# A change to a kernel

A Trainium2 kernel in raw Bass. Each change is traced through the code before it is run; then its result is given, and at the end why.

## The inputs

The reference program's inputs, by name, type and shape:

~~~text
x: float32 [2, 1024, 256]
cond_1024: float32 [2, 256]
L0_cond_gate_w: float32 [768, 4]
L0_cond_gate_b: float32 [4]
L0_cond_time_w: float32 [256, 8]
L0_cond_time_b: float32 [8]
L0_cond_ew1: float32 [4, 256, 1024]
L0_cond_eb1: float32 [4, 1024]
L0_cond_ew2: float32 [4, 1024, 256]
L0_cond_eb2: float32 [4, 256]
L0_cond_sw1: float32 [256, 1024]
L0_cond_sb1: float32 [1024]
L0_cond_sw2: float32 [1024, 256]
L0_cond_sb2: float32 [256]
L1_cond_W_z: float32 [256, 256]
L1_cond_U_z: float32 [256, 256]
L1_cond_C_z: float32 [256, 256]
L1_cond_b_z: float32 [256]
L1_cond_W_r: float32 [256, 256]
L1_cond_U_r: float32 [256, 256]
L1_cond_C_r: float32 [256, 256]
L1_cond_b_r: float32 [256]
L1_cond_W: float32 [256, 256]
L1_cond_U: float32 [256, 256]
L1_cond_C: float32 [256, 256]
L1_cond_b: float32 [256]
~~~

## The kernel

This version passes the check below. Parts that the changes do not touch are left out, as marked.

~~~python
from contextlib import ExitStack
import numpy as np
import concourse.bass as bass
from concourse import mybir
ALU = mybir.AluOpType
ACT = mybir.ActivationFunctionType
AX = mybir.AxisListType
F32 = mybir.dt.float32
F16 = mybir.dt.float16
BF16 = mybir.dt.bfloat16
I32 = mybir.dt.int32
P = 128
GATES = 3
R, Z, C = range(GATES)
GAIN = 2.0 ** 12
FP16_MAX = 65504.0
TOKENS = 64
STEPS = 16
TILES_HELD = 12
FIRST_LAG = 10
LAG = 3
RANK = 512
FILL = 40
H_FILL = 20
IDLE_FILL = (256, 512)
def moe_gru_kernel(nc, x, cond, gate_w, gate_b, time_w, time_b, ew1, eb1, ew2, eb2, sw1, sb1, sw2, sb2,
                   w_z, u_z, c_z, b_z, w_r, u_r, c_r, b_r, w_h, u_h, c_h, b_h, branch_mask, out):
    B, T, D = x.shape
    E, _, H = ew1.shape
    BR = E + 1
    KC = D // P
    CT = TOKENS
    CH = T // CT
    COLS = CT * B
    REGION = KC * COLS
    HT = H // P
    SC = STEPS * B
    ST = KC * B
    BODIES = CT // STEPS
    XT = T // P
    THIRD = T // 3
# ... lines 42 to 46 left out
    MASKED = {1: (THIRD, 2 * THIRD), 2: (0, THIRD)}
    def token_ranges(c, e):
        lo, hi = MASKED.get(e, (0, 0))
        cuts = sorted({0, CT, *(min(max(v - c * CT, 0), CT) for v in (lo, hi))})
        return [(a, b, not lo <= c * CT + a < hi) for a, b in zip(cuts, cuts[1:])]
    FIRST_BRANCHES = [e for e in (0, 1, 3, 4, 2) if any(on for *_, on in token_ranges(0, e))]
    TILES = [[(e, j) for e in (FIRST_BRANCHES if c == 0 else range(BR)) for j in range(HT)] for c in range(CH)]
    TILE0 = [sum(map(len, TILES[:c])) for c in range(CH + 1)]
    SCALED = {}
    for c in range(CH):
        n_scaled = 0 if c < 2 else SCALED[TILE0[c] - 1]
        for i, (e, j) in enumerate(TILES[c]):
            n_scaled += e < E
            SCALED[TILE0[c] + i] = n_scaled
    UP, DOWN, BIAS, TURN, PROJECT = "up", "down", "bias", "turn", "project"
    SIDE = {(t, w): [] for t in range(CT) for w in range(2)}
    TURNS = [(t, 1) for t in range(1, CT, STEPS)]
    for slot in TURNS:
        SIDE[slot].append((TURN, 0, 0))
    units = []
    for i in range(BR * HT + LAG):
        if i < BR * HT:
            units += [(UP, i, 0), (UP, i, 1)]
        if i == LAG:
            units += [(BIAS, 0, 0), (BIAS, 0, 1)]
        if i >= LAG:
            units += [(DOWN, i - LAG, 0), (DOWN, i - LAG, 1)]
    for t in range(CT):
        for w in range(2):
            while units and len(SIDE[t, w]) < 1 + w:
                SIDE[t, w].append(units.pop(0))
                DOWN_STEP = t
    assert not units
    GELU_STEP = {}
    for (t, w), some in SIDE.items():
        for kind, i, k in some:
            if kind == UP and k == 1:
                GELU_STEP.setdefault(t + w, []).append(i)
    RESIDUAL_STEP = DOWN_STEP + 1
    projections = {w: [(g, m, k) for g in ((C,), (R, Z))[w] for m in range(KC) for k in range(KC)] for w in range(2)}
    for t in range(RESIDUAL_STEP + 1, CT):
        for w in range(2):
            while projections[w] and len(SIDE[t, w]) < 1 + w:
                SIDE[t, w].append((PROJECT, *projections[w].pop(0)))
    assert not any(projections.values())
    SEEDS = {(24, 0): (C, 0), (26, 0): (C, 1), (24, 1): (R, 0), (26, 1): (R, 1), (28, 1): (Z, 0), (30, 1): (Z, 1)}
    ROW_B1, ROW_BG, ROW_COND = 0, BR * HT, BR * HT + GATES * KC
    ROWS = ROW_COND + B * KC
    ctx = ExitStack()
    with ctx:
        def sb(name, shape, dt=F32):
            return ctx.enter_context(nc.sbuf_tensor(name, shape, dt))
        def pb(name):
            return ctx.enter_context(nc.psum_tensor(name, [P, RANK], F32))
        def sem(name):
            return ctx.enter_context(nc.semaphore(name))
# ... lines 103 to 105 left out
        nothing = sb("nothing", [P, B])
# ... lines 107 to 115 left out
        wx = sb("wx", [P, GATES, KC, D])
        uf = sb("uf", [P, GATES, KC, D])
        cf = sb("cf", [P, GATES, KC, D])
        u_high = sb("u_high", [P, GATES, KC, D], F16)
        u_mid = sb("u_mid", [P, GATES, KC, D], F16)
# ... lines 121 to 124 left out
        ident16 = sb("ident16", [P, P], BF16)
        ones = sb("ones", [P, P])
        gate_w_sb = sb("gate_w_sb", [P, 3, KC, E])
        time_w_sb = sb("time_w_sb", [P, KC, 2 * E])
        bias_row = sb("bias_row", [1, 3 * E])
        umax = sb("umax", [P, 1])
        uall = sb("uall", [P, 1])
        w_scale = sb("w_scale", [P, 1])
        h_unscale = sb("h_unscale", [P, 1])
        half_s = sb("half_s", [P, ST])
        seg_part = sb("seg_part", [P, KC * B, 8])
        agg = sb("agg", [P, 3, KC, B])
# ... lines 137 to 139 left out
        logit = sb("logit", [B, E])
        small = sb("small", [B, 8])
        score = sb("score", [B, E])
        above = sb("above", [B, E, E])
        equal = sb("equal", [B, E, E])
        before = sb("before", [B, E, E])
# ... lines 146 to 148 left out
        keep_warm = sb("keep_warm", [P, RANK], BF16)
# ... lines 150 to 162 left out
        up_ps = [pb("up0_ps"), pb("up1_ps")]
        y_ps = pb("y_ps")
# ... lines 165 to 170 left out
        gain = lambda g: 2.0 * GAIN if g == C else GAIN
# ... lines 172 to 175 left out
        u_in_sem = sem("u_in_sem")
        wx_in = sem("wx_in")
        cond_mats_in = sem("cond_mats_in")
# ... lines 179 to 188 left out
        umax_local = sem("umax_local")
        umax_shared = sem("umax_shared")
        w_scale_made = sem("w_scale_made")
        u_chain = sem("u_chain")
        u_split = sem("u_split")
        wx_scaled = sem("wx_scaled")
        gbias_summed = sem("gbias_summed")
# ... lines 196 to 198 left out
        agg_made = sem("agg_made")
        logits_made = sem("logits_made")
        logits_shifted = sem("logits_shifted")
        exp_made = sem("exp_made")
# ... lines 203 to 207 left out
        up_done = sem("up_done")
        gelu_done = sem("gelu_done")
# ... lines 210 to 222 left out
        PARTS_STEP = 4
        P_HIGH, P_LOW, H_HIGH, H_LOW = 1, 2, 3, 4
        BLEND_STEP = 3
        block = ctx.enter_context(nc.Block())
        def scale_tile(engine, c, n, e, done):
            some = token_ranges(c, e)
            for a, b, on in some:
                cols = hidden[:, n % TILES_HELD, a * B:b * B].rearrange("p (t b) -> p t b", b=B)
                w = (expert_w[:, e, :] if on else nothing[:, :]).unsqueeze(1).broadcast_to([P, b - a, B])
                ins = engine.tensor_tensor(cols, cols, w, ALU.mult)
            ins.then_inc(done, 1)
        @block.sync
        def _(sp):
# ... lines 236 to 240 left out
            def load_mats(to, some, done):
                for g in range(GATES):
                    sp.dma_start(to[:, g, :, :], some[g].rearrange("(k p) n -> p k n", p=P)).then_inc(done, 16)
            def load_up(e):
                w1 = ew1[e, :, :] if e < E else sw1
                sp.dma_start(up_w[:, e, :, :], w1.rearrange("(k p) n -> p k n", p=P)).then_inc(up_in[e], 16)
            def load_down(e):
                w2 = ew2[e, :, :] if e < E else sw2
                sp.dma_start(down_w[:, e, :, :], w2.rearrange("(j p) n -> p j n", p=P)).then_inc(down_in[e], 16)
# ... lines 250 to 260 left out
            for e in range(BR):
                if e not in first:
                    load_up(e)
                    load_down(e)
            for n in range(CH * BODIES):
                sp.wait_ge(turned_copied, n + 1)
                for b in range(B):
                    sp.dma_start(out[b, n * STEPS:(n + 1) * STEPS, :], out_rows[b:SC:B, n % 2, :]
                                 ).then_inc(out_written[n % 2], 16)
            for i in range(2):
                sp.wait_ge(out_written[i], CH * BODIES // 2 * B * 16)
        @block.gpsimd
        def _(pool):
            pool.memset(ones[:, :], 1.0).then_inc(ident_made, 1)
            pool.memset(ident[:, :], 0.0).then_inc(pool_chain, 1)
            pool.wait_ge(pool_chain, 1)
            pool.affine_select(out=ident[:, :], in_=ident[:, :], compare_op=ALU.not_equal, fill=1.0,
                               base=0, pattern=[[-1, P]], channel_multiplier=1).then_inc(ident_made, 1)
            pool.wait_ge(ident_made, 2)
            pool.tensor_copy(ident16[:, :], ident[:, :]).then_inc(ident_made, 1)
            pool.wait_ge(umax_local, 1)
            pool.partition_all_reduce(uall[:, :], umax[:, :], P,
                                      bass.bass_isa.ReduceOp.max).then_inc(umax_shared, 1)
            pool.wait_ge(w_scale_made, 1)
            flat = lambda w: w[:, :, :, :].rearrange("p g k n -> p (g k n)")
            pool.tensor_scalar(flat(uf), flat(uf), w_scale[:, :], FP16_MAX, ALU.mult, ALU.min).then_inc(u_chain, 1)
            pool.wait_ge(u_chain, 1)
            pool.tensor_scalar(flat(uf), flat(uf), -FP16_MAX, None, ALU.max).then_inc(u_chain, 1)
            pool.wait_ge(u_chain, 2)
            pool.tensor_copy(flat(u_high), flat(uf)).then_inc(u_chain, 1)
            pool.wait_ge(u_chain, 3)
            pool.tensor_tensor(flat(u_mid), flat(uf), flat(u_high), ALU.subtract).then_inc(u_split, 1)
            pool.wait_ge(wx_in, 16 * GATES)
            for g in range(GATES):
                w = wx[:, g, :, :].rearrange("p k n -> p (k n)")
                pool.tensor_scalar(w, w, gain(g), None, ALU.mult).then_inc(wx_scaled, 1)
            pool.wait_ge(expert_w_made, 1)
            for c in range(1, CH):
                for i, (e, _) in enumerate(TILES[c]):
                    n = TILE0[c] + i
                    if e < E:
                        pool.wait_ge(gelu_done, n + 1)
                        scale_tile(pool, c, n, e, scaled)
        @block.scalar
        def _(act):
            act.dma_start(small_rows[ROW_B1:ROW_B1 + E * HT, :],
                          eb1.rearrange("e (t p) -> (e t) p", p=P)).then_inc(small_in, 16)
            act.dma_start(small_rows[ROW_B1 + E * HT:ROW_B1 + BR * HT, :],
                          sb1.rearrange("(t p) -> t p", p=P)).then_inc(small_in, 16)
            for g in range(GATES):
                act.dma_start(small_rows[ROW_BG + g * KC:ROW_BG + (g + 1) * KC, :],
                              b_in[g].rearrange("(k p) -> k p", p=P)).then_inc(small_in, 16)
            act.dma_start(small_rows[ROW_COND:ROW_COND + B * KC, :],
                          cond.rearrange("b (k p) -> (b k) p", p=P)).then_inc(small_in, 16)
            act.dma_start(gate_w_sb[:, :, :, :], gate_w.rearrange("(s k p) n -> p s k n", p=P, k=KC)).then_inc(gate_in, 16)
            act.dma_start(time_w_sb[:, :, :], time_w.rearrange("(k p) n -> p k n", p=P)).then_inc(gate_in, 16)
            act.dma_start(bias_row[:, 0:2 * E], time_b.rearrange("(a n) -> a n", a=1)).then_inc(gate_in, 16)
            act.dma_start(bias_row[:, 2 * E:3 * E], gate_b.rearrange("(a n) -> a n", a=1)).then_inc(gate_in, 16)
            act.dma_start(bias2_rows[0:E, :], eb2).then_inc(gate_in, 16)
            act.dma_start(bias2_rows[E:BR, :], sb2.rearrange("(a n) -> a n", a=1)).then_inc(gate_in, 16)
            act.dma_start(mask_rows[:, :], branch_mask).then_inc(gate_in, 16)
            for i in range(XT):
                act.wait_ge(x_turned, i + 1)
                act.activation(feat[:, :, i * P * B:(i + 1) * P * B].rearrange("p k (t b) -> p k b t", b=B),
                               turn_ps[i % 2][:, :].rearrange("p (k b t) -> p k b t", k=KC, b=B),
                               ACT.Copy).then_inc(x_copied, 1)
                if i == 3:
                    act.wait_ge(cols_copied, 1)
                    act.activation(cond_tanh[:, :], small_cols[:, ROW_COND:ROW_COND + B * KC], ACT.Tanh,
                                   scale=0.5).then_inc(silu_tanh, 1)
            act.wait_ge(logits_shifted, 1)
            act.activation(score[:, :], logit[:, :], ACT.Exp).then_inc(exp_made, 1)
            def gelu(c, i):
                e, j = TILES[c][i]
                n = TILE0[c] + i
                if n >= TILES_HELD:
                    act.wait_ge(down_done, n - TILES_HELD + 1)
                act.wait_ge(up_done, n + 1)
                at = ROW_B1 + e * HT + j
                act.activation(hidden[:, n % TILES_HELD, :], up_ps[n % 2][:, 0:COLS], ACT.Gelu_apprx_tanh,
                               bias=small_cols[:, at:at + 1]).then_inc(gelu_done, 1)
            def gate_tanh(s, g):
                c, t = divmod(s, CT)
                act.wait_ge(preact, s * GATES + g + 1)
                act.activation((tanh_r, tanh_z, c_now)[g].rearrange("p (m b) -> p m b", b=B),
                               gate_v[g][:, c % 2, :, t, :], ACT.Tanh, scale=0.5 / GAIN).then_inc(act_done, 1)
            def copy_rows(n):
                act.wait_ge(turned, n + 1)
                if n >= 2:
                    act.wait_ge(out_written[n % 2], n // 2 * B * 16)
                act.activation(out_rows[:, n % 2, :], rows_ps, ACT.Copy).then_inc(turned_copied, 1)
            for i in range(len(TILES[0])):
                gelu(0, i)
            for s in range(T):
                c, t = divmod(s, CT)
                gate_tanh(s, R)
                gate_tanh(s, Z)
                gate_tanh(s, C)
                if c < CH - 1:
                    for i in GELU_STEP.get(t, ()):
                        gelu(c + 1, i)
                if t % STEPS == 2 and s >= STEPS:
                    act.wait_ge(blended, (s + 1) * BLEND_STEP + 2)
                    copy_rows(s // STEPS - 1)
            copy_rows(CH * BODIES - 1)
        @block.vector
        def _(dve):
            chain = [0]
            def link(ins):
                chain[0] += 1
                ins.then_inc(setup_chain, 1)
                dve.wait_ge(setup_chain, chain[0])
            dve.memset(keep_warm[:, :], 1.0).then_inc(warm_made, 1)
            dve.memset(before[:, :, :], 0.0)
            dve.memset(nothing[:, :], 0.0)
# ... lines 376 to 385 left out
            for q, (lo, hi) in enumerate(((0, 2 * P), (2 * P, THIRD), (THIRD, 4 * P), (4 * P, 2 * THIRD),
                                          (2 * THIRD, 6 * P), (6 * P, 7 * P), (7 * P, T))):
                if q == 2:
                    dve.wait_ge(rows_turned, 1)
                    dve.tensor_copy(small_cols[:, :], y_ps[:, 0:ROWS]).then_inc(cols_copied, 1)
                if q == 3:
                    dve.wait_ge(silu_tanh, 1)
                    link(dve.scalar_tensor_tensor(cond_silu[:, :], cond_tanh[:, :], 1.0,
                                                  small_cols[:, ROW_COND:ROW_COND + B * KC], ALU.add, ALU.mult))
                    dve.tensor_scalar(cond_silu[:, :], cond_silu[:, :], 0.5, None, ALU.mult).then_inc(silu_made, 1)
                dve.wait_ge(x_copied, -(-hi // P))
                last = dve.tensor_reduce(
# ... lines 398 to 408 left out
            dve.tensor_scalar(flat[:, 1:3, :], flat[:, 1:3, :], 1.0 / (T - THIRD), None,
                              ALU.mult).then_inc(agg_made, 1)
            dve.wait_ge(logits_made, 1)
            link(dve.tensor_copy(modul[:, :], y_ps[0:B, 64:64 + 2 * E]))
            link(dve.tensor_scalar(modul[:, 0:E], modul[:, 0:E], 1.0, None, ALU.add))
            link(dve.tensor_tensor(logit[:, :], y_ps[0:B, 64 + 2 * E:64 + 3 * E], modul[:, 0:E], ALU.mult))
            link(dve.tensor_tensor(logit[:, :], logit[:, :], modul[:, E:2 * E], ALU.add))
            link(dve.tensor_reduce(small[:, 0:1], logit[:, :], AX.X, ALU.max))
            dve.tensor_scalar(logit[:, :], logit[:, :], small[:, 0:1], None, ALU.subtract
                              ).then_inc(logits_shifted, 1)
            dve.wait_ge(exp_made, 1)
            link(dve.tensor_reduce(small[:, 1:2], score[:, :], AX.X, ALU.add))
            link(dve.reciprocal(small[:, 2:3], small[:, 1:2]))
            link(dve.tensor_scalar(score[:, :], score[:, :], small[:, 2:3], None, ALU.mult))
            s_j = score[:, :].unsqueeze(1).broadcast_to([B, E, E])
            s_e = score[:, :].unsqueeze(2).broadcast_to([B, E, E])
            dve.tensor_tensor(above[:, :, :], s_j, s_e, ALU.is_gt)
            link(dve.tensor_tensor(equal[:, :, :], s_j, s_e, ALU.is_equal))
            link(dve.tensor_tensor(equal[:, :, :], equal[:, :, :], before[:, :, :], ALU.mult))
            link(dve.tensor_tensor(above[:, :, :], above[:, :, :], equal[:, :, :], ALU.add))
            link(dve.tensor_reduce(rank[:, :], above[:, :, :], AX.X, ALU.add))
            link(dve.scalar_tensor_tensor(picked[:, 0:E], rank[:, :], 1.5, score[:, :], ALU.is_lt, ALU.mult))
            link(dve.tensor_reduce(small[:, 3:4], picked[:, 0:E], AX.X, ALU.add))
            link(dve.tensor_scalar(small[:, 3:4], small[:, 3:4], 1e-8, None, ALU.add))
            link(dve.reciprocal(small[:, 4:5], small[:, 3:4]))
            link(dve.tensor_scalar(picked[:, 0:E], picked[:, 0:E], small[:, 4:5], None, ALU.mult))
            dve.tensor_tensor(spread[:, :, :], picked[:, :].unsqueeze(2).broadcast_to([B, BR, B]),
                              ident[0:B, 0:B].unsqueeze(1).broadcast_to([B, BR, B]), ALU.mult
                              ).then_inc(spread_made, 1)
            dve.wait_ge(weights_shared, 1)
            dve.tensor_copy(branch_w[:, :], y_ps[0:BR, 16:16 + B])
            dve.tensor_copy(expert_w[:, :, :].rearrange("p e b -> p (e b)"), y_ps[:, 0:BR * B]
                            ).then_inc(expert_w_made, 1)
            dve.wait_ge(expert_w_made, 1)
            dve.wait_ge(gate_in, 16 * 7)
            def make_rows(lo, hi):
                return dve.tensor_tensor(
                    branch_rows[:, lo * B:hi * B].rearrange("e (t b) -> e t b", b=B),
                    mask_rows[:, lo:hi].unsqueeze(2).broadcast_to([BR, hi - lo, B]),
                    branch_w[:, :].unsqueeze(1).broadcast_to([BR, hi - lo, B]), ALU.mult)
            make_rows(0, CT).then_inc(rows_made, 1)
            def scale_first(lo, hi):
                for i in range(lo, hi):
                    e, _ = TILES[0][i]
                    if e < E:
                        dve.wait_ge(gelu_done, i + 1)
                        scale_tile(dve, 0, i, e, scaled_first)
            scale_first(0, 4)
            dve.wait_ge(u_in_sem, 16 * GATES)
            link(dve.tensor_reduce(umax[:, :], uf[:, :, :, :].rearrange("p g k n -> p (g k n)"), AX.X,
                                   ALU.max, apply_absolute_value=True))
            dve.tensor_scalar(umax[:, :], umax[:, :], 2.0 ** -100, None, ALU.max).then_inc(umax_local, 1)
            scale_first(4, 8)
            dve.wait_ge(gbias_summed, 1)
            gb = gate_ps[0][:, 0:GATES * KC * B].rearrange("p (g k b) -> p (g k) b", k=KC, b=B)
            bg = small_cols[:, ROW_BG:ROW_BG + GATES * KC].unsqueeze(2).broadcast_to([P, GATES * KC, B])
            link(dve.tensor_tensor(gate_bias[:, :, :, :].rearrange("p g k b -> p (g k) b"), gb, bg, ALU.add))
            dve.tensor_scalar(gate_bias[:, 0:C, :, :], gate_bias[:, 0:C, :, :], gain(R), None, ALU.mult)
            dve.tensor_scalar(gate_bias[:, C, :, :], gate_bias[:, C, :, :], gain(C), None, ALU.mult
                              ).then_inc(gbias_made, 1)
            dve.wait_ge(umax_shared, 1)
            link(dve.tensor_scalar(w_scale[:, :].bitcast(I32), uall[:, :].bitcast(I32), 0x7F800000, None,
                                   ALU.bitwise_and))
            link(dve.reciprocal(w_scale[:, :], w_scale[:, :]))
            link(dve.tensor_scalar(w_scale[:, :], w_scale[:, :], 2.0 ** 14, GAIN * 2.0 ** -6, ALU.mult, ALU.min))
            dve.tensor_scalar(w_scale[:, :], w_scale[:, :], GAIN * 2.0 ** -14, None, ALU.max).then_inc(w_scale_made, 1)
            dve.wait_ge(w_scale_made, 1)
            link(dve.reciprocal(half_s[:, 0:1], w_scale[:, :]))
            link(dve.tensor_scalar(half_s[:, 0:1], half_s[:, 0:1], 0.5 * GAIN, None, ALU.mult))
            dve.tensor_copy(half_s[:, 1:ST], half_s[:, 0:1].broadcast_to([P, ST - 1]))
            link(dve.tensor_scalar(h_unscale[:, :], w_scale[:, :], 1.0 / GAIN, None, ALU.mult))
            scale_first(8, 12)
            def seed(c, g, m):
                dve.tensor_copy(gate_v[g][:, c % 2, m, :, :],
                                gate_bias[:, g, m, :].unsqueeze(1).broadcast_to([P, CT, B])).then_inc(seeded, 1)
            dve.wait_ge(gbias_made, 1)
            dve.wait_ge(banks_marked, 1)
            for g in range(GATES):
                for m in range(KC):
                    seed(0, g, m)
                    scale_first(12 + 2 * (g * KC + m), 14 + 2 * (g * KC + m))
            dve.memset(cand, 0.0)
            make_rows(CT, T).then_inc(rows_made, 1)
            scale_first(24, len(TILES[0]))
            def residual(c, k):
                if k == 0:
                    dve.wait_ge(down_done, TILE0[c + 1])
                here = feat[:, k, c * COLS:(c + 1) * COLS]
                dve.tensor_tensor(here, y_ps[:, k * COLS:(k + 1) * COLS], here, ALU.add).then_inc(feat_ready, 1)
            for k in range(KC):
                residual(0, k)
            def side(c, t, window):
                if c == CH - 1:
                    return
                if (t, window) in SEEDS:
                    seed(c + 1, *SEEDS[t, window])
                if t == RESIDUAL_STEP:
                    residual(c + 1, window)
            sq = lambda ap: ap.rearrange("p (m b) -> p m b", b=B)
            for s in range(T):
                c, t = divmod(s, CT)
                parts = s * PARTS_STEP
                dve.wait_ge(act_done, s * GATES + R + 1)
                dve.wait_ge(part_ready, parts + H_HIGH)
                dve.scalar_tensor_tensor(p_cur[:, :, 0:B], sq(tanh_r), 1.0, sq(h_now), ALU.add, ALU.mult
                                         ).then_inc(part_ready, 1)
                dve.wait_ge(part_ready, parts + PARTS_STEP + P_HIGH)
                dve.tensor_tensor(p_low[:, :, 0:B], p_cur[:, :, 0:B], p_bits[:, :, 1:2 * B:2], ALU.subtract
                                  ).then_inc(part_ready, 1)
                dve.wait_ge(act_done, s * GATES + Z + 1)
                dve.wait_ge(blended, (s + 1) * BLEND_STEP)
                dve.scalar_tensor_tensor(blend_v[:, :, 0], tanh_z, 1.0, half_s[:, :], ALU.add, ALU.mult
# ... lines 521 to 523 left out
                side(c, t, 1)
                dve.wait_ge(act_done, s * GATES + C + 1)
                dve.wait_ge(blended, (s + 1) * BLEND_STEP + 2)
                dve.tensor_tensor_scan(h_cur[:, 0, :], cand, blend[:, :], 0.0, ALU.mult, ALU.add
                                       ).then_inc(part_ready, 1)
                dve.wait_ge(part_ready, parts + PARTS_STEP + H_HIGH)
                dve.tensor_tensor(h_low[:, 0, :], h_now, h_high, ALU.subtract).then_inc(part_ready, 1)
                dve.tensor_scalar(half_h[:, :], h_now, -0.5, None, ALU.mult).then_inc(blended, 1)
                body, row = divmod(s, STEPS)
                if row == 0 and body >= 2:
# ... lines 534 to 542 left out
        def _(pe):
            mm = pe.matmul
            pe.wait_ge(ident_made, 3)
            for i in range(XT):
# ... lines 547 to 556 left out
                if i == 1:
                    pe.wait_ge(small_in, 16 * (2 + GATES + 1))
                    pe.transpose(y_ps[:, 0:ROWS], small_rows[0:ROWS, :], ident[0:ROWS, 0:ROWS]).then_inc(rows_turned, 1)
            pe.wait_ge(gate_in, 16 * 7)
            pe.wait_ge(silu_made, 1)
            silu_v = cond_silu[:, :].rearrange("p (b k) -> p k b", k=KC)
            for k in range(KC):
                mm(y_ps[0:B, 64:64 + 2 * E], silu_v[:, k, :], time_w_sb[:, k, :], start=(k == 0), stop=False,
                   skip_group_check=True)
            mm(y_ps[0:B, 64:64 + 2 * E], ones[0:1, 0:B], bias_row[:, 0:2 * E], start=False, stop=True,
               skip_group_check=True)
            pe.wait_ge(cond_mats_in, 16 * GATES)
            cond_v = small_cols[:, ROW_COND:ROW_COND + B * KC].rearrange("p (b k) -> p k b", k=KC)
            def cond_part(g):
                for m in range(KC):
                    at = (g * KC + m) * B
                    for k in range(KC):
                        last = mm(gate_ps[0][:, at:at + B], cf[:, g, k, m * P:(m + 1) * P], cond_v[:, k, :],
                                  start=(g == 0 and m == 0 and k == 0), stop=(k == KC - 1),
                                  skip_group_check=True)
                return last
            cond_part(R)
            pe.wait_ge(agg_made, 1)
            for s in range(3):
                for k in range(KC):
                    mm(y_ps[0:B, 64 + 2 * E:64 + 3 * E], agg[:, s, k, :], gate_w_sb[:, s, k, :], start=False, stop=False,
                       skip_group_check=True)
            mm(y_ps[0:B, 64 + 2 * E:64 + 3 * E], ones[0:1, 0:B], bias_row[:, 2 * E:3 * E], start=False, stop=True,
               skip_group_check=True).then_inc(logits_made, 1)
            cond_part(Z)
            cond_part(C).then_inc(gbias_summed, 1)
            def up(c, i, k):
                e, j = TILES[c][i]
                n = TILE0[c] + i
                if k == 0:
                    if c <= 1 and j == 0:
                        pe.wait_ge(up_in[e], 16)
                    if n >= 2:
                        pe.wait_ge(gelu_done, n - 1)
                last = mm(up_ps[n % 2][:, 0:COLS], up_w[:, e, k, j * P:(j + 1) * P],
                          feat[:, k, c * COLS:(c + 1) * COLS], start=(k == 0), stop=(k == KC - 1),
                          skip_group_check=True)
                if k == KC - 1:
                    last.then_inc(up_done, 1)
            def down(c, i, m):
                e, j = TILES[c][i]
                n = TILE0[c] + i
                if m == 0:
                    if c <= 1 and j == 0:
                        pe.wait_ge(down_in[e], 16)
                    if e == E:
                        pe.wait_ge(gelu_done, n + 1)
                    elif c == 0:
                        pe.wait_ge(scaled_first, SCALED[n])
                    else:
# ... lines 612 to 616 left out
            def output_bias(c, m):
                if m == 0:
                    if c > 0:
                        pe.wait_ge(feat_ready, c * KC)
                    if c <= 1:
                        pe.wait_ge(rows_made, c + 1)
                mm(y_ps[:, m * COLS:(m + 1) * COLS], bias2_rows[:, m * P:(m + 1) * P],
                   branch_rows[:, c * COLS:(c + 1) * COLS], start=(m == 0), stop=False, skip_group_check=True)
            def project(c, g, m, k):
                at = (c % 2) * REGION + m * COLS
                mm(gate_ps[g][:, at:at + COLS], wx[:, g, k, m * P:(m + 1) * P], feat[:, k, c * COLS:(c + 1) * COLS],
                   start=False, stop=False, skip_group_check=True)
            def turn_body(n):
                pe.wait_ge(body_added, n + 1)
                for k in range(KC):
                    last = pe.transpose(rows_ps[:, k * P:(k + 1) * P], out_feat[:, n % 2, k, :], ident[:, :])
                last.then_inc(turned, 1)
            first_tiles = len(TILES[0])
            for i in range(first_tiles + FIRST_LAG):
                if i < first_tiles:
                    for k in range(KC):
                        up(0, i, k)
                if i == FIRST_LAG:
                    pe.wait_ge(spread_made, 1)
                    mm(y_ps[:, 0:BR * B], ones[0:B, :], spread[:, :, :].rearrange("q e b -> q (e b)"),
                       start=True, stop=True, skip_group_check=True)
                    mm(y_ps[0:BR, 16:16 + B], picked[:, :], ident[0:B, 0:B], start=False, stop=True,
                       skip_group_check=True).then_inc(weights_shared, 1)
                if i == FIRST_LAG + 1:
                    for m in range(KC):
                        output_bias(0, m)
                if i > FIRST_LAG:
                    for m in range(KC):
                        down(0, i - FIRST_LAG - 1, m)
                if i == FIRST_LAG + 8:
                    pe.wait_ge(gbias_made, 1)
                    pe.wait_ge(warm_made, 1)
                    for g in range(GATES):
                        last = mm(gate_ps[g][:, :], keep_warm[:, 0:P], keep_warm[:, :], start=True, stop=True,
                                  skip_group_check=True)
                    last.then_inc(banks_marked, 1)
            for m in range(KC):
                down(0, first_tiles - 1, m)
            pe.wait_ge(wx_scaled, GATES)
            pe.wait_ge(seeded, GATES * KC)
            for k in range(KC):
                pe.wait_ge(feat_ready, k + 1)
                for g in range(GATES):
                    for m in range(KC):
                        project(0, g, m, k)
            pe.wait_ge(u_split, 1)
            HIGH_PRODUCTS = [(m, k, w) for m in range(KC) for k in range(KC) for w in (u_high, u_mid)]
            LOW_PRODUCTS = [(m, k, u_high) for m in range(KC) for k in range(KC)]
            def recur(s, g, low, product, last_of_sum=False):
                m, k, w = product
                c, t = divmod(s, CT)
                at = (c % 2) * REGION + m * COLS + t * B
                width = B if last_of_sum else min(FILL if g == C else H_FILL, RANK - at)
                if g == C:
                    moving = p_low[:, k, 0:width] if low else p_bits[:, k, 1:2 * width:2]
                elif low:
                    moving = h_low[:, 0:width // B, k * B:(k + 1) * B]
                else:
                    moving = h_bits[:, 0:width // B, 4 * k * B + 3:4 * (k + 1) * B:4]
                return mm(gate_ps[g][:, at:at + width], w[:, g, k, m * P:(m + 1) * P], moving, start=False,
                          stop=last_of_sum, skip_group_check=True)
            def side(c, t, window):
                for what, *of in SIDE[t, window]:
                    if what == TURN:
                        n = c * BODIES + t // STEPS
                        if n > 0:
                            pe.wait_ge(blended, (c * CT + t + 1) * BLEND_STEP + 2)
                            if n > 1:
                                pe.wait_ge(turned_copied, n - 1)
                            turn_body(n - 1)
                    elif c < CH - 1:
                        i, k = of[0], of[1]
                        if what == UP:
                            up(c + 1, i, k)
                        elif what == DOWN:
                            down(c + 1, i, k)
                        elif what == BIAS:
                            output_bias(c + 1, k)
                        else:
                            g, m, k = of
                            if m == 0 and k == 0:
                                pe.wait_ge(feat_ready, (c + 2) * KC)
                                pe.wait_ge(seeded, (c + 2) * GATES * KC)
                            if g == Z and k == 0:
                                pe.wait_ge(act_done, (c * CT + t) * GATES + Z + 1)
                            project(c + 1, g, m, k)
                real = 0 if c == CH - 1 else sum(what != TURN for what, *_ in SIDE[t, window])
                turning = (t, window) in TURNS
                if real == 0 or c == CH - 1:
                    for _ in range(1 + window - turning):
                        mm(up_ps[0][:, 0:IDLE_FILL[window]], ident16[:, :], keep_warm[:, 0:IDLE_FILL[window]],
                           start=True, stop=True, skip_group_check=True)
            for s in range(T):
                c, t = divmod(s, CT)
                parts = s * PARTS_STEP
                pe.wait_ge(part_ready, parts + H_HIGH)
                for product in HIGH_PRODUCTS:
                    recur(s, R, False, product)
                pe.wait_ge(part_ready, parts + H_LOW)
                for product in LOW_PRODUCTS:
                    last = recur(s, R, True, product, product is LOW_PRODUCTS[-1])
                last.then_inc(preact, 1)
                for product in HIGH_PRODUCTS:
                    recur(s, Z, False, product)
                for product in LOW_PRODUCTS:
                    last = recur(s, Z, True, product, product is LOW_PRODUCTS[-1])
                last.then_inc(preact, 1)
                side(c, t, 0)
                pe.wait_ge(part_ready, parts + PARTS_STEP + P_HIGH)
                for product in HIGH_PRODUCTS:
                    recur(s, C, False, product)
                pe.wait_ge(part_ready, parts + PARTS_STEP + P_LOW)
                for product in LOW_PRODUCTS:
                    last = recur(s, C, True, product, product is LOW_PRODUCTS[-1])
                last.then_inc(preact, 1)
                side(c, t, 1)
            turn_body(CH * BODIES - 1)
_INS = ['x', 'cond_1024', 'L0_cond_gate_w', 'L0_cond_gate_b', 'L0_cond_time_w', 'L0_cond_time_b',
# ... lines 740 to 743 left out
def kernel(**inputs):
# ... lines 745 to 754 left out
    args = [nc.dram_tensor(name, a.shape, mybir.dt.from_np(a.dtype), kind="ExternalInput").ap()
            for name, a in arrays.items()]
    out = nc.dram_tensor("out", (b, t, d), F32, kind="ExternalOutput").ap()
# ... lines 758 to 761 left out
~~~

## The check

Each version is built for the chip and then run in the instruction-level simulator with its race detector on. The run must end, and the outputs must be finite and agree with the reference within bounds. A version can fail by a data race, a semaphore race, a deadlock, NaN or inf, wrong values, a read of memory that it has not written, or a refusal by the build. The simulator fills memory that was never written with NaN and refuses most reads of bytes that still belong to an earlier tile.

## Change 1, to the kernel above

~~~diff
--- before.py
+++ after.py
@@ -22,7 +22,8 @@
 RANK = 512
 FILL = 40
 H_FILL = 20
-IDLE_FILL = (256, 512)
+IDLE_FILL = (256, 384)
+IDLE_AT = 128
 def moe_gru_kernel(nc, x, cond, gate_w, gate_b, time_w, time_b, ew1, eb1, ew2, eb2, sw1, sb1, sw2, sb2,
                    w_z, u_z, c_z, b_z, w_r, u_r, c_r, b_r, w_h, u_h, c_h, b_h, branch_mask, out):
     B, T, D = x.shape
@@ -58,7 +59,7 @@
         for i, (e, j) in enumerate(TILES[c]):
             n_scaled += e < E
             SCALED[TILE0[c] + i] = n_scaled
-    UP, DOWN, BIAS, TURN, PROJECT = "up", "down", "bias", "turn", "project"
+    UP, DOWN, BIAS, TURN, PROJECT, IDLE = "up", "down", "bias", "turn", "project", "idle"
     SIDE = {(t, w): [] for t in range(CT) for w in range(2)}
     TURNS = [(t, 1) for t in range(1, CT, STEPS)]
     for slot in TURNS:
@@ -67,6 +68,8 @@
     for i in range(BR * HT + LAG):
         if i < BR * HT:
             units += [(UP, i, 0), (UP, i, 1)]
+        if i < LAG:
+            units.append((IDLE, 0, 0))
         if i == LAG:
             units += [(BIAS, 0, 0), (BIAS, 0, 1)]
         if i >= LAG:
@@ -281,19 +284,6 @@
             pool.wait_ge(umax_local, 1)
             pool.partition_all_reduce(uall[:, :], umax[:, :], P,
                                       bass.bass_isa.ReduceOp.max).then_inc(umax_shared, 1)
-            pool.wait_ge(w_scale_made, 1)
-            flat = lambda w: w[:, :, :, :].rearrange("p g k n -> p (g k n)")
-            pool.tensor_scalar(flat(uf), flat(uf), w_scale[:, :], FP16_MAX, ALU.mult, ALU.min).then_inc(u_chain, 1)
-            pool.wait_ge(u_chain, 1)
-            pool.tensor_scalar(flat(uf), flat(uf), -FP16_MAX, None, ALU.max).then_inc(u_chain, 1)
-            pool.wait_ge(u_chain, 2)
-            pool.tensor_copy(flat(u_high), flat(uf)).then_inc(u_chain, 1)
-            pool.wait_ge(u_chain, 3)
-            pool.tensor_tensor(flat(u_mid), flat(uf), flat(u_high), ALU.subtract).then_inc(u_split, 1)
-            pool.wait_ge(wx_in, 16 * GATES)
-            for g in range(GATES):
-                w = wx[:, g, :, :].rearrange("p k n -> p (k n)")
-                pool.tensor_scalar(w, w, gain(g), None, ALU.mult).then_inc(wx_scaled, 1)
             pool.wait_ge(expert_w_made, 1)
             for c in range(1, CH):
                 for i, (e, _) in enumerate(TILES[c]):
@@ -328,8 +318,6 @@
                     act.wait_ge(cols_copied, 1)
                     act.activation(cond_tanh[:, :], small_cols[:, ROW_COND:ROW_COND + B * KC], ACT.Tanh,
                                    scale=0.5).then_inc(silu_tanh, 1)
-            act.wait_ge(logits_shifted, 1)
-            act.activation(score[:, :], logit[:, :], ACT.Exp).then_inc(exp_made, 1)
             def gelu(c, i):
                 e, j = TILES[c][i]
                 n = TILE0[c] + i
@@ -351,6 +339,14 @@
                 act.activation(out_rows[:, n % 2, :], rows_ps, ACT.Copy).then_inc(turned_copied, 1)
             for i in range(len(TILES[0])):
                 gelu(0, i)
+                if i == 3:
+                    act.wait_ge(logits_shifted, 1)
+                    act.activation(score[:, :], logit[:, :], ACT.Exp).then_inc(exp_made, 1)
+                if i in (24, 26, 28):
+                    g = (i - 24) // 2
+                    act.wait_ge(wx_in, 16 * GATES)
+                    w = wx[:, g, :, :].rearrange("p k n -> p (k n)")
+                    act.activation(w, w, ACT.Copy, scale=gain(g)).then_inc(wx_scaled, 1)
             for s in range(T):
                 c, t = divmod(s, CT)
                 gate_tanh(s, R)
@@ -435,6 +431,10 @@
             dve.tensor_tensor(spread[:, :, :], picked[:, :].unsqueeze(2).broadcast_to([B, BR, B]),
                               ident[0:B, 0:B].unsqueeze(1).broadcast_to([B, BR, B]), ALU.mult
                               ).then_inc(spread_made, 1)
+            dve.wait_ge(u_in_sem, 16 * GATES)
+            link(dve.tensor_reduce(umax[:, :], uf[:, :, :, :].rearrange("p g k n -> p (g k n)"), AX.X,
+                                   ALU.max, apply_absolute_value=True))
+            dve.tensor_scalar(umax[:, :], umax[:, :], 2.0 ** -100, None, ALU.max).then_inc(umax_local, 1)
             dve.wait_ge(weights_shared, 1)
             dve.tensor_copy(branch_w[:, :], y_ps[0:BR, 16:16 + B])
             dve.tensor_copy(expert_w[:, :, :].rearrange("p e b -> p (e b)"), y_ps[:, 0:BR * B]
@@ -453,12 +453,7 @@
                     if e < E:
                         dve.wait_ge(gelu_done, i + 1)
                         scale_tile(dve, 0, i, e, scaled_first)
-            scale_first(0, 4)
-            dve.wait_ge(u_in_sem, 16 * GATES)
-            link(dve.tensor_reduce(umax[:, :], uf[:, :, :, :].rearrange("p g k n -> p (g k n)"), AX.X,
-                                   ALU.max, apply_absolute_value=True))
-            dve.tensor_scalar(umax[:, :], umax[:, :], 2.0 ** -100, None, ALU.max).then_inc(umax_local, 1)
-            scale_first(4, 8)
+            scale_first(0, 6)
             dve.wait_ge(gbias_summed, 1)
             gb = gate_ps[0][:, 0:GATES * KC * B].rearrange("p (g k b) -> p (g k) b", k=KC, b=B)
             bg = small_cols[:, ROW_BG:ROW_BG + GATES * KC].unsqueeze(2).broadcast_to([P, GATES * KC, B])
@@ -466,30 +461,42 @@
             dve.tensor_scalar(gate_bias[:, 0:C, :, :], gate_bias[:, 0:C, :, :], gain(R), None, ALU.mult)
             dve.tensor_scalar(gate_bias[:, C, :, :], gate_bias[:, C, :, :], gain(C), None, ALU.mult
                               ).then_inc(gbias_made, 1)
+            scale_first(6, 10)
             dve.wait_ge(umax_shared, 1)
             link(dve.tensor_scalar(w_scale[:, :].bitcast(I32), uall[:, :].bitcast(I32), 0x7F800000, None,
                                    ALU.bitwise_and))
             link(dve.reciprocal(w_scale[:, :], w_scale[:, :]))
             link(dve.tensor_scalar(w_scale[:, :], w_scale[:, :], 2.0 ** 14, GAIN * 2.0 ** -6, ALU.mult, ALU.min))
-            dve.tensor_scalar(w_scale[:, :], w_scale[:, :], GAIN * 2.0 ** -14, None, ALU.max).then_inc(w_scale_made, 1)
-            dve.wait_ge(w_scale_made, 1)
+            link(dve.tensor_scalar(w_scale[:, :], w_scale[:, :], GAIN * 2.0 ** -14, None, ALU.max))
             link(dve.reciprocal(half_s[:, 0:1], w_scale[:, :]))
             link(dve.tensor_scalar(half_s[:, 0:1], half_s[:, 0:1], 0.5 * GAIN, None, ALU.mult))
             dve.tensor_copy(half_s[:, 1:ST], half_s[:, 0:1].broadcast_to([P, ST - 1]))
-            link(dve.tensor_scalar(h_unscale[:, :], w_scale[:, :], 1.0 / GAIN, None, ALU.mult))
-            scale_first(8, 12)
+            dve.tensor_scalar(h_unscale[:, :], w_scale[:, :], 1.0 / GAIN, None, ALU.mult)
             def seed(c, g, m):
                 dve.tensor_copy(gate_v[g][:, c % 2, m, :, :],
                                 gate_bias[:, g, m, :].unsqueeze(1).broadcast_to([P, CT, B])).then_inc(seeded, 1)
+            def mats(w, g):
+                return w[:, g, :, :].rearrange("p k n -> p (k n)")
+            for g in range(GATES):
+                dve.tensor_scalar(mats(uf, g), mats(uf, g), w_scale[:, :], FP16_MAX, ALU.mult, ALU.min
+                                  ).then_inc(u_chain, 1)
+                scale_first(10 + 4 * g, 11 + 4 * g)
+                dve.wait_ge(u_chain, 2 * g + 1)
+                dve.tensor_scalar(mats(u_high, g), mats(uf, g), -FP16_MAX, None, ALU.max).then_inc(u_chain, 1)
+                scale_first(11 + 4 * g, 12 + 4 * g)
+                dve.wait_ge(u_chain, 2 * g + 2)
+                dve.scalar_tensor_tensor(mats(u_mid, g), mats(uf, g), -FP16_MAX, mats(u_high, g), ALU.max,
+                                         ALU.subtract).then_inc(u_split, 1)
+                scale_first(12 + 4 * g, 14 + 4 * g)
             dve.wait_ge(gbias_made, 1)
             dve.wait_ge(banks_marked, 1)
             for g in range(GATES):
                 for m in range(KC):
                     seed(0, g, m)
-                    scale_first(12 + 2 * (g * KC + m), 14 + 2 * (g * KC + m))
+                    scale_first(22 + g * KC + m, 23 + g * KC + m)
             dve.memset(cand, 0.0)
+            scale_first(28, len(TILES[0]))
             make_rows(CT, T).then_inc(rows_made, 1)
-            scale_first(24, len(TILES[0]))
             def residual(c, k):
                 if k == 0:
                     dve.wait_ge(down_done, TILE0[c + 1])
@@ -565,7 +572,6 @@
                    skip_group_check=True)
             mm(y_ps[0:B, 64:64 + 2 * E], ones[0:1, 0:B], bias_row[:, 0:2 * E], start=False, stop=True,
                skip_group_check=True)
-            pe.wait_ge(cond_mats_in, 16 * GATES)
             cond_v = small_cols[:, ROW_COND:ROW_COND + B * KC].rearrange("p (b k) -> p k b", k=KC)
             def cond_part(g):
                 for m in range(KC):
@@ -575,16 +581,6 @@
                                   start=(g == 0 and m == 0 and k == 0), stop=(k == KC - 1),
                                   skip_group_check=True)
                 return last
-            cond_part(R)
-            pe.wait_ge(agg_made, 1)
-            for s in range(3):
-                for k in range(KC):
-                    mm(y_ps[0:B, 64 + 2 * E:64 + 3 * E], agg[:, s, k, :], gate_w_sb[:, s, k, :], start=False, stop=False,
-                       skip_group_check=True)
-            mm(y_ps[0:B, 64 + 2 * E:64 + 3 * E], ones[0:1, 0:B], bias_row[:, 2 * E:3 * E], start=False, stop=True,
-               skip_group_check=True).then_inc(logits_made, 1)
-            cond_part(Z)
-            cond_part(C).then_inc(gbias_summed, 1)
             def up(c, i, k):
                 e, j = TILES[c][i]
                 n = TILE0[c] + i
@@ -636,6 +632,20 @@
                 if i < first_tiles:
                     for k in range(KC):
                         up(0, i, k)
+                if i == 1:
+                    pe.wait_ge(cond_mats_in, 16 * GATES)
+                    cond_part(R)
+                if i == 2:
+                    pe.wait_ge(agg_made, 1)
+                    for q in range(3):
+                        for k in range(KC):
+                            mm(y_ps[0:B, 64 + 2 * E:64 + 3 * E], agg[:, q, k, :], gate_w_sb[:, q, k, :], start=False,
+                               stop=False, skip_group_check=True)
+                    mm(y_ps[0:B, 64 + 2 * E:64 + 3 * E], ones[0:1, 0:B], bias_row[:, 2 * E:3 * E], start=False,
+                       stop=True, skip_group_check=True).then_inc(logits_made, 1)
+                    cond_part(Z)
+                if i == 3:
+                    cond_part(C).then_inc(gbias_summed, 1)
                 if i == FIRST_LAG:
                     pe.wait_ge(spread_made, 1)
                     mm(y_ps[:, 0:BR * B], ones[0:B, :], spread[:, :, :].rearrange("q e b -> q (e b)"),
@@ -664,7 +674,7 @@
                 for g in range(GATES):
                     for m in range(KC):
                         project(0, g, m, k)
-            pe.wait_ge(u_split, 1)
+            pe.wait_ge(u_split, GATES)
             HIGH_PRODUCTS = [(m, k, w) for m in range(KC) for k in range(KC) for w in (u_high, u_mid)]
             LOW_PRODUCTS = [(m, k, u_high) for m in range(KC) for k in range(KC)]
             def recur(s, g, low, product, last_of_sum=False):
@@ -680,6 +690,9 @@
                     moving = h_bits[:, 0:width // B, 4 * k * B + 3:4 * (k + 1) * B:4]
                 return mm(gate_ps[g][:, at:at + width], w[:, g, k, m * P:(m + 1) * P], moving, start=False,
                           stop=last_of_sum, skip_group_check=True)
+            def idle(window):
+                mm(up_ps[0][:, IDLE_AT:IDLE_AT + IDLE_FILL[window]], ident16[:, :], keep_warm[:, 0:IDLE_FILL[window]],
+                   start=False, stop=True, skip_group_check=True)
             def side(c, t, window):
                 for what, *of in SIDE[t, window]:
                     if what == TURN:
@@ -689,6 +702,9 @@
                             if n > 1:
                                 pe.wait_ge(turned_copied, n - 1)
                             turn_body(n - 1)
+                    elif what == IDLE:
+                        if c < CH - 1:
+                            idle(window)
                     elif c < CH - 1:
                         i, k = of[0], of[1]
                         if what == UP:
@@ -709,8 +725,7 @@
                 turning = (t, window) in TURNS
                 if real == 0 or c == CH - 1:
                     for _ in range(1 + window - turning):
-                        mm(up_ps[0][:, 0:IDLE_FILL[window]], ident16[:, :], keep_warm[:, 0:IDLE_FILL[window]],
-                           start=True, stop=True, skip_group_check=True)
+                        idle(window)
             for s in range(T):
                 c, t = divmod(s, CT)
                 parts = s * PARTS_STEP
~~~

### Trace

1. The diff, in order.
 - `IDLE_FILL` becomes (256, 384) and `IDLE_AT = 128` is new.
 - A new unit kind `IDLE` is added, one after each `UP` pair for i = 0, 1, 2.
 - Pool loses the `uf`/`u_high`/`u_mid` split and the `wx` scaling.
 - ACT runs `Exp` after gelu 3 and scales `wx` after gelus 24, 26 and 28.
 - DVE takes `umax` earlier, drops `w_scale_made`, does the split per gate and re-cuts `scale_first`.
 - PE moves `cond_part` and the gate logits into the first tile loop, and waits `u_split` for 3.
 - Idle matmuls write `up_ps[0][:, 128:...]` with `start=False`, both from `side` and from the new units.

2. Sizes. `SEEDS` uses m in {0, 1}, so KC = 2. `turn_ps` as `(k b t)` filling 512 columns gives B = 2, so COLS = 128 and REGION = 256. The quarter list ends at `(7 * P, T)`, so T = 1024 and CH = 16. Branch names 0..4 give BR = 5. The ACT hooks at 24..28 fit HT = 8: chunk 0 omits branch 2 and has 32 tiles, later chunks have 40. `TILE0[c]` is even for every c.

3. Does `up(0, 0)` still see its `feat`? The `agg_made` wait no longer precedes it. PE does wait `silu_made`, which DVE raises after its q = 2 wait `x_copied` >= 4. Tokens 0..63 come from copy 0, so the read is ordered. Whether `turn_ps` shares a bank with `up_ps` is in a left-out line, so nothing is concluded there.

4. Prologue deadlock? PE i = 1 waits `cond_mats_in`, i = 2 waits `agg_made`, and DVE reaches that from `x_copied` alone. ACT gelu 3 needs `up_done` 4, which PE raises at i = 3 after `logits_made` at i = 2. Then `logits_shifted`, `exp_made` and `spread_made` follow, before PE i = 10. DVE's `scale_first(6, 10)` needs gelu 9, whose up is at PE i = 9. `scale_first(20, 22)` needs gelu 21: up at PE i = 21, `down_done` 10, and those downs need at most 11 scaled tiles. `gbias_made` precedes PE i = 18. No cycle.

5. Coverage of `scale_first`: 0-6, 6-10, three groups of four (10-22), six singles (22-28), then 28 onward. Each tile appears once and in order, so `SCALED` counts still match. Tiles 24..31 belong to branch 4 and are skipped.

6. The split. `u_chain` goes 1..6, with waits 2g+1 and 2g+2 that match. `u_high` is the clamped fp16, and `u_mid` is max(uf, -FP16_MAX) minus `u_high`: the same values as before. `w_scale` is linked before use. `h_unscale` lost its link, but the `u_chain` waits on later DVE instructions follow it in the FIFO queue. `w_scale_made` has no printed waiter left. `u_split` >= 3 covers all gates.

7. `wx` on ACT: it waits `wx_in` 48, scales in place by a float and raises `wx_scaled` to 3, which PE awaits before projecting. In `y_ps`, the logit columns 72..75 are written `start=False` after the modulation group cleared the bank, so they overwrite. The `start=True` at i = 10 follows `spread_made`, after DVE's reads.

8. Step budget for units: 80 ups, 2 biases, 80 downs and 3 idles make 165, plus 4 turns is 169 slots at three per step. The last unit is at t = 56, so `RESIDUAL_STEP` = 57. Projections start at 58 and need four steps, ending at 61. The asserts hold.

9. Idle values. `start=False` leaves the `has_written` bits of a live `up` sum alone, and columns 128..511 do not touch 0..127. An `up` with `start=True` cleared the bank before the first idle, so that idle overwrites. Later sums of ones stay finite and unread.

10. Where do the new idles land? (0,0): UP0 k0. (0,1): UP0 k1, IDLE. (1,0): UP1 k0. (1,1): TURN, UP1 k1. (2,0): IDLE. (2,1): UP2 k0, k1. (3,0): IDLE. `GELU_STEP` gives gelu 0 at step 1, gelu 1 at step 2, gelu 2 at step 3, each after `gate_tanh(s, C)`.

11. Can an idle meet a gelu on bank `up_ps[0]`? The idle at (0,1) precedes the step-1 C matmuls. Gelu 0 comes after the tanh that waits for their `preact`, and matmuls complete in order, so this one closes. The idle at (3,0) follows UP2's wait `gelu_done` >= n-1, which covers gelu 0, and precedes gelu 2 through `preact`. It closes too.

12. The idle at (2,0): gelu of tile `TILE0[c+1]` (even, so `up_ps[0][:, 0:128]`) is queued on ACT after `gate_tanh` C of step 1. Before this idle PE waits `part_ready` up to `parts + H_LOW` of step 2. The four increments per step are DVE's p_cur, p_low, scan and h_low; the last two need `act_done` of step 1's C tanh, which comes before the gelu in ACT's queue. UP1's wait is `gelu_done` >= TILE0[c+1], one short of gelu 0. The turn waits on `blended` and, later, on `turned_copied`; the printed `turned_copied` increments come from earlier copies. The first PE wait covering gelu 0 is UP2's at (2,1), after the idle. So a PE write to columns 128..383 and an ACT read of columns 0..127 in one bank have no order.

13. Do disjoint columns excuse it? The Trainium skill's PSUM page says different engines on one bank and quadrant collide even at disjoint columns, and asks for guarding by bank. The code follows this elsewhere: `if g == Z and k == 0: pe.wait_ge(act_done, ...)` guards a projection into the other region of the Z bank. The gelu probably ends first in time, but that is not ordering.

14. Weighing: prologue, split, counts and values close. The remaining fault is the unordered bank access at (2,0) in every chunk before the last. The doubt is whether the detector counts disjoint columns and needs ordering rather than overlap in time. The forecast is a data race by bank conflict.

Verdict before the run: it fails with a data race (chance of passing: 32 in 100).

### Result

The version failed with a data race.

~~~text
PsumBankConflict: PSUM bank conflict (core 0): PE WRITE(up0_ps) and the earlier Activation READ(up0_ps) both use PSUM bank 5, partitions 0-31, and nothing orders them: the earlier instruction is Activation instruction #65 and engine PE is only synchronized with Activation instructions through #64.
Prior Instruction I-1409 : ACT Activation wait:S[up_done]>=33 out=[dt.float32@hidden_set+1024:[[1536, 128], [1, 128]]] in=[dt.float32@up0_ps_set:[[512, 128], [1, 128]], dt.float32@small_cols_set:[[50, 128], [1, 1]], 1, 0] func=ActivationFunctionType.Gelu_apprx_tanh  update:S[gelu_done]++1
Current Instruction I-26780 :  PE Matmult out=[dt.float32@up0_ps_set+128:[[512, 128], [1, 256]]] in=[dt.bfloat16@keep_warm_set:[[512, 128], [1, 256]], dt.bfloat16@ident16_set:[[128, 128], [1, 128]]] start_tensor_calc=False stop_tensor_calc=True tile_size=(128, 128) tile_position=(0, 0) 
~~~

## Trying a fix

Step 12 found it: the Matmult into `up0_ps_set+128`, 256 wide, is the `IDLE` at (2,0). The `up_done` >= 33 gelu is tile 32, Activation #65; PE is ordered only through #64. That idle needs a wait on `gelu_done` >= `TILE0[c + 1] + 1`.

~~~diff
--- before.py
+++ after.py
@@ -70,5 +70,5 @@
             units += [(UP, i, 0), (UP, i, 1)]
         if i < LAG:
-            units.append((IDLE, 0, 0))
+            units.append((IDLE, i, 0))
         if i == LAG:
             units += [(BIAS, 0, 0), (BIAS, 0, 1)]
@@ -705,4 +705,5 @@
                     elif what == IDLE:
                         if c < CH - 1:
+                            pe.wait_ge(gelu_done, TILE0[c + 1] + of[0])
                             idle(window)
                     elif c < CH - 1:
~~~

The three idles wait for counts `TILE0[c + 1]` + 0, 1 and 2. The second covers the gelu at fault. Gelus 0 and 1 follow C tanhs of steps 1 and 2, whose `preact` precedes the idles at (2,0) and (3,0), so no cycle forms. Later idles follow the last down's `gelu_done` wait. The risk is a second fault after this point, such as in values; the prologue apparently ran clean. Chance of passing: 88 in 100.

The patched version passed the check.

The pass confirms that, in the simulator, a `gelu_done` wait before each inserted idle clears the conflict and blocks nothing; the patched version was not run on a chip. It cures the fault. At (2,0) PE gives up the overlap of its idle with gelu 0. The count for i = 0 orders nothing new, and the one for i = 2 asks for a gelu on `up_ps[1]`, more than that idle needs.

## Why change 1 failed

The rule that decides is per bank and quadrant, in the Trainium skill's PSUM page, so disjoint columns do not help. In the kernel before change 1, idles came where `real == 0` or in the last chunk, after waits that covered the gelus on `up_ps[0]`.

On a chip the PSUM page says an overlap in time corrupts the read and raises an error; whether they would overlap is not run.

The trace in hindsight. The forecast was right. Step 12 decided it, with step 10's placement and step 13's rule.

Step 12 is false in one aside: "The first PE wait covering gelu 0 is UP2's at (2,1)". The C sum of step 2 first waits `parts + PARTS_STEP + P_HIGH`, whose DVE increment needs `act_done` from step 2's R tanh, queued on ACT after gelu 0. Both waits come after the idle, so the finding stands.

Step 4 is false where it says that DVE reaches `agg_made` "from `x_copied` alone". DVE also waits for `rows_turned` at q = 2 and for `silu_tanh` at q = 3. PE raises `rows_turned` before its first tile loop, and ACT raises `silu_tanh` before its first gelu, so the finding of no cycle stands.

Step 14's doubt is settled: the detector counts disjoint columns and asks for ordering. "Every chunk before the last" is shown by the run only for the first. Step 3 left `turn_ps` aliasing to left-out lines; the patched version's pass supports it in the simulator only.

To carry over. When filler matmuls are inserted among units that share a PSUM bank and quadrant with another engine's accesses, find for each slot an earlier wait that covers the latest such access, even when the columns are disjoint. If there is none, give the filler its own wait or move it behind one that covers the access. The other engine's next access there must in turn be ordered after the filler, for instance by an increment on the filler or on a later matmul (not on a `nop`) that the other engine waits for at or before that access.
